# A change to a kernel

A Trainium2 kernel in raw Bass. Each change is traced through the code before it is run; then its result is given, and at the end why.

## The inputs

From the reference program:

~~~python
kernel_name = 'mk_metaformer_d1_conv_nchw128_r2_22f4ad'
~~~

The reference program's inputs, by name, type and shape:

~~~text
x: float32 [32, 64, 56, 56]
L0_conv_weight: float32 [64, 64, 3, 3]
L0_conv_gamma: float32 [64]
L0_conv_beta: float32 [64]
L0_conv_bn_mean: float32 [64]
L0_conv_bn_var: float32 [64]
L0_ffn_sigma: float32 [16]
L0_ffn_phi: float32 [2048, 16]
L0_ffn_M_u: float32 [4, 3, 64, 64]
L0_ffn_M_phi_plus: float32 [4, 16, 64, 64]
L0_ffn_M_phi_minus: float32 [4, 16, 64, 64]
L0_ffn_log_weights: float32 [4]
L0_ffn_gumbel: float32 [4]
~~~

## The kernel

This version passes the check below. Parts that the changes do not touch are left out, as marked.

~~~python
from contextlib import ExitStack
import numpy as np
import concourse.bass as bass
# ... lines 4 to 9 stand in the diff
AX = mybir.AxisListType.X
NIMG, CH, HGT, WID = 32, 64, 56, 56
TOK = HGT * WID
NBR = 4
KF, KU = 16, 3
PHI_LEN = 2048
NFFT = 4096
NA = 32
NB = TOK // NA
NSLOT = 64
NALPHA = 32
NROW = 2 * NSLOT
NUNIT = NSLOT // 2
NF = 2 * NALPHA
NK = 2 * KF + KU
KI = 64
KROWS = KI + NK
NPAIR = NIMG // 2
ZCOLS = NIMG * CH + NK
CROWS = 8
NCONV = HGT // CROWS
CW = CROWS * WID
ACH = 4
NTOK = NA // ACH
# ... lines 34 to 39 stand in the diff
    if s:
        return [s + 128 * al for al in range(NALPHA)]
    return [128 * al for al in range(16)] + [64 + 128 * al for al in range(16)]
def constants():
# ... lines 44 to 47 left out
    s2[0], s2[1] = 1.0, (-1.0) ** b
    for s in range(1, NSLOT):
        th = 2 * np.pi * s * b / 128
# ... lines 51 to 57 stand in the diff
        f = np.array(slot_frequencies(s))[None, :]
        th = 2 * np.pi * f * a / NFFT
        c, sn = np.cos(th), np.sin(th)
# ... lines 61 to 63 left out
        if s == 0:
# ... lines 65 to 70 left out
            g[:] = 0.0
            g[0, 0, :16], g[1, 0, :16] = ci[:16], -si[:16]
            g[0, 1, 16:], g[1, 1, 16:] = ci[16:], -si[16:]
# ... lines 74 to 88 stand in the diff
            ib[:, h, sl, :, :, :, h, sl, :] = inv[:, sl].transpose(0, 3, 1, 2, 4)
    inv = ib.reshape(NUNIT, 128, 4 * 128)
    center = np.kron(np.eye(2), np.eye(CH) - 1.0 / CH)
    t = (np.arange(NMASK) * MASKG)[None, :] + NA * b[:, None]
    mask = np.stack([t < (TOK >> i) for i in range(NBR)], -1)
# ... lines 94 to 100 stand in the diff
    return {k: np.ascontiguousarray(v, dtype=np.float32) for k, v in out.items()}
def rsqrt_steps(nc, link, y, v, t0, t1):
    link(nc.vector.tensor_scalar(t0.bitcast(I32), v.bitcast(I32), 1, None, ALU.logical_shift_right))
# ... lines 104 to 108 left out
RSQRT_STEPS = 2 + 3 * NEWTON
def two_by_two(eng, count, body, last_apart=0):
    body(0, 0, 1)
    body(1, 1, 1)
    with eng.Fori(1, (count - last_apart) // 2) as h:
        body(2 * h, 0, h + 1)
        body(2 * h + 1, 1, h + 1)
    for n in range(count - last_apart, count):
        body(n, n % 2, n // 2 + 1)
def known(n, *values):
    return isinstance(n, int) and n in values
def after_wait(eng, sem):
# ... lines 121 to 127 stand in the diff
        def sem(name):
            return own.enter_context(nc.semaphore(name))
        w_raw = sb("w_raw", [128, CH * 9])
        w_diag = sb("w_diag", [128, 9, 128])
        bn = sb("bn", [128, 16])
        mix = sb("mix", [128, 64])
# ... lines 134 to 138 left out
        mask_rs = sb("mask_rs", [128, NMASK, NB])
        sgn_a = sb("sgn_a", [KI, NA])
        phi = sb("phi", [KI, NA, KF])
# ... lines 142 to 157 stand in the diff
            for h in range(2):
                half = slice(CH * h, CH * h + CH)
                sp.dma_start(w_raw[half, :], d["weight"].rearrange("o i h w -> o (i h w)")).then_inc(loaded["conv"], 16)
                for n, name in enumerate(("gamma", "beta", "bn_mean", "bn_var")):
                    sp.dma_start(bn[half, n:n + 1], d[name].rearrange("(o a) -> o a", a=1)).then_inc(loaded["bn"], 16)
            sp.dma_start(keep["ident"][:], d["c_ident"]).then_inc(loaded["const"], 16)
            sp.dma_start(keep["center"][:], d["c_center"]).then_inc(loaded["const"], 16)
            sp.dma_start(phi[:], d["phi"].rearrange("(b a) k -> b a k", a=NA)).then_inc(loaded["phi"], 16)
            sp.dma_start(sig[:, 0, :], d["sigma"].partition_broadcast(KI)).then_inc(loaded["phi"], 16)
            sp.dma_start(sgn_a[:], d["c_sign_a"]).then_inc(loaded["phi"], 16)
            sp.dma_start(mix[:, 0:4], d["log_weights"].partition_broadcast(128)).then_inc(loaded["mix"], 16)
            sp.dma_start(mix[:, 4:8], d["gumbel"].partition_broadcast(128)).then_inc(loaded["mix"], 16)
            sp.dma_start(s1[:], d["c_step1"]).then_inc(loaded["mask"], 16)
# ... lines 171 to 197 stand in the diff
            act.wait_ge(step, 1)
            for h in range(2):
                half = slice(CH * h, CH * h + CH)
                nc.scalar.activation(w_diag[half, :, half], w_raw[half, :].rearrange("o (i t) -> o t i", t=9),
                                     ACT.Sign).then_inc(signed, 1)
            act.wait_ge(exp_in, 1)
            nc.scalar.activation(mix[:, 12:16], mix[:, 12:16], ACT.Exp).then_inc(exp_done, 1)
        @block.tensor
        def _(pe):
            pe.wait_ge(loaded["const"], 32)
            pe.wait_ge(signed, 2)
            for t in range(9):
                mm = nc.tensor.transpose(p_w[:, t // 4, 128 * (t % 4):128 * (t % 4) + 128], w_diag[:, t, :],
                                         keep["ident"][:])
            mm.then_inc(turned, 1)
            pe.wait_ge(filt_ready, 1)
            for c in range(4):
                nc.tensor.matmul(p_f[:, c, 0:8 * NK], s1[0:KI, :], filt[:, 8 * c:8 * c + 8, :],
                                 start=True, stop=True).then_inc(filt_dft, 1)
        @block.vector
        def _(dve):
            n = [0]
            def link(ins):
                n[0] += 1
                ins.then_inc(step, 1)
                dve.wait_ge(step, n[0])
            link(nc.vector.memset(w_diag[:], 0.0))
            link(nc.vector.memset(filt[:], 0.0))
            for k in range(KU):
                link(nc.vector.memset(filt[0:1, k, 2 * KF + k:2 * KF + k + 1], 1.0))
            dve.wait_ge(pow_done, 1)
# ... lines 229 to 234 stand in the diff
            dve.wait_ge(loaded["conv"], 32)
            link(nc.vector.tensor_reduce(bn[:, 4:5], w_raw[:], AX, ALU.add, apply_absolute_value=True))
            link(nc.vector.tensor_scalar(bn[:, 5:6], bn[:, 3:4], 1e-5, None, ALU.add))
            rsqrt_steps(nc, link, bn[:, 6:7], bn[:, 5:6], bn[:, 7:8], bn[:, 8:9])
            link(nc.vector.tensor_tensor(bn[:, 9:10], bn[:, 6:7], bn[:, 0:1], ALU.mult))
            link(nc.vector.scalar_tensor_tensor(keep["bn"][:, 0:1], bn[:, 4:5], 1.0 / (9 * CH), bn[:, 9:10],
                                                ALU.mult, ALU.mult))
            link(nc.vector.tensor_tensor(bn[:, 10:11], bn[:, 2:3], bn[:, 9:10], ALU.mult))
            link(nc.vector.tensor_tensor(keep["bn"][:, 1:2], bn[:, 1:2], bn[:, 10:11], ALU.subtract))
# ... lines 244 to 246 left out
            dve.wait_ge(loaded["mix"], 32)
            link(nc.vector.tensor_tensor(mix[:, 8:12], mix[:, 0:4], mix[:, 4:8], ALU.add))
            link(nc.vector.tensor_reduce(mix[:, 16:17], mix[:, 8:12], AX, ALU.max))
            nc.vector.tensor_scalar(mix[:, 12:16], mix[:, 8:12], mix[:, 16:17], None, ALU.subtract).then_inc(exp_in, 1)
            dve.wait_ge(exp_done, 1)
# ... lines 252 to 257 left out
            hard, soft, weight = mix[:, 32:36], mix[:, 20:24], mix[:, 36:40]
# ... lines 259 to 275 left out
            for g in range(NMASK):
                link(nc.vector.tensor_scalar(keep["step1"][:, g, :], s1[:], mask_cs[:, g:g + 1], None, ALU.mult))
                link(nc.vector.tensor_tensor(keep["last"][:, g, :], s2[:], mask_rs[:, g, :], ALU.mult))
            for c in range(4):
# ... lines 280 to 307 stand in the diff
        x1_t = sb("x1_t", [NB, NTOK, TW])
        u_t = [sb(f"u_t{i}", [NB, NTOK, TW]) for i in range(2)]
        sq2 = sb("sq2", [NB, NTOK, TW])
        z_sb = sb("z_sb", [NROW, NTOK, TW])
        st1 = sb("st1", [NB, 5, 64])
        st2 = sb("st2", [NB, 6, 64])
        pad = keep["pad"]
        p_cen = own.enter_context(nc.psum_tensor("p_cen", [128, 2, 512], F32))
# ... lines 316 to 322 stand in the diff
                "cen_ready", "conv_ready", "xt_ready", "rt_ready", "z_ready", "sign_done", "xt_copied", "xt_squared",
                "z_saved", "y_saved", "r_done", "sq2_done", "u_done", "ssq1_done", "x1_done", "u_centered",
                "rstd2_done", "x1_stored", "z_stored", "norm_step"))
        sp_turn = sem("sp_turn")
        x_pairs = d["x"].rearrange("(q i) c h w -> q (i c) (h w)", i=2)
        block = own.enter_context(nc.Block())
        @block.sync
        def _(sp):
            def load(q, slot):
                sp.dma_start(x_in[slot][:], x_pairs[q]).then_inc(x_loaded[slot], 16)
# ... lines 333 to 337 left out
            def body(q, slot, use):
# ... lines 339 to 343 left out
                if not known(q, NPAIR - 2, NPAIR - 1):
                    sp.wait_ge(xt_ready, NTOK * q + NTOK)
                    after_wait(sp, sp_turn)
# ... lines 347 to 354 stand in the diff
            store_z(NPAIR - 1)
            sp.wait_ge(x1_stored, 16 * NPAIR)
            sp.wait_ge(z_stored, 16 * NPAIR + 16)
        @block.tensor
        def _(pe):
# ... lines 360 to 368 left out
            def center(q, slot, use):
                pe.wait_ge(x_loaded[slot], 16 * use)
# ... lines 371 to 379 left out
            def body(q, slot, use):
# ... lines 381 to 383 left out
                for c in range(NTOK):
# ... lines 385 to 387 left out
                    for j in range(ACH):
                        a = ACH * c + j
                        mm = nc.tensor.matmul(p_xt[0:NB, c % 2, 128 * j:128 * j + 128], x[:, a:TOK:NA],
                                              keep["center"][:], start=True, stop=True)
                    mm.then_inc(xt_ready, 1)
                if not known(q, 0, 1):
                    step1(q - 2, slot, q)
                for c in range(NCONV):
# ... lines 396 to 398 left out
                    for t in range(9):
                        rows = slice(CROWS * c + t // 3, CROWS * c + t // 3 + CROWS)
                        mm = nc.tensor.matmul(p_conv[:, c % 2, 0:CW], keep["conv_w"][:, t, :],
                                              pad[:, rows, t % 3:t % 3 + WID], start=(t == 0), stop=(t == 8))
                    mm.then_inc(conv_ready, 1)
# ... lines 404 to 406 left out
                for c in range(NTOK):
                    if not (is_first(q) and c < 2):
                        pe.wait_ge(x1_done, NTOK * q + c - 1)
                    for j in range(ACH):
                        a = ACH * c + j
                        mm = nc.tensor.transpose(p_rt[0:NB, c % 2, 128 * j:128 * j + 128], conv_y[:, a:TOK:NA],
                                                 keep["ident"][:])
                    mm.then_inc(rt_ready, 1)
# ... lines 415 to 418 left out
        def _(act):
            def save_z(q):
                act.wait_ge(z_stored, 16 * q + 16)
                for c in range(NTOK):
                    act.wait_ge(z_ready, NTOK * q + c + 1)
                    nc.scalar.activation(z_sb[:, c, :], p_cen[:, c % 2, :], ACT.Copy).then_inc(z_saved, 1)
# ... lines 425 to 432 left out
            def body(q, slot, use):
# ... lines 434 to 437 left out
                for c in range(NTOK):
                    act.wait_ge(xt_ready, NTOK * q + c + 1)
                    nc.scalar.activation(xc_t[:, c, :], p_xt[0:NB, c % 2, :], ACT.Copy).then_inc(xt_copied, 1)
# ... lines 441 to 447 left out
                for c in range(NCONV):
                    act.wait_ge(conv_ready, NCONV * q + c + 1)
                    nc.scalar.activation(conv_y[:, CW * c:CW * c + CW], p_conv[:, c % 2, 0:CW], ACT.Identity,
                                         bias=keep["bn"][:, 1:2], scale=keep["bn"][:, 0:1]).then_inc(y_saved, 1)
# ... lines 452 to 458 left out
        def _(pool):
            def normed(q, slot):
                for c in range(4):
# ... lines 462 to 464 left out
                    nc.gpsimd.tensor_tensor(v, v, r, ALU.mult).then_inc(u_done, 1)
            def body(q, slot, use):
                for c in range(NCONV):
                    pool.wait_ge(y_saved, NCONV * q + c + 1)
                    v = conv_y[:, CW * c:CW * c + CW]
                    nc.gpsimd.tensor_tensor(v, v, x_in[slot][:, CW * c:CW * c + CW], ALU.add).then_inc(r_done, 1)
                if not is_first(q):
                    normed(q - 1, 1 - slot)
                for h in range(2):
# ... lines 474 to 479 stand in the diff
        def _(dve):
            STEPS2 = 2 + 1 + RSQRT_STEPS
            STEPS1 = 1 + RSQRT_STEPS + 2 + 2 + 1
# ... lines 483 to 493 left out
            def body(q, slot, use):
                first = is_first(q)
                base = 0 if first else STEPS1 + (q - 1) * (STEPS1 + 3 + RSQRT_STEPS)
                n = [0]
                def link(ins):
                    n[0] += 1
                    ins.then_inc(step, 1)
                    dve.wait_ge(step, base + n[0])
                for h in range(2):
                    dve.wait_ge(xt_squared, NTOK * q + 4 * h + 4)
                    nc.vector.tensor_reduce(st1[:, 0, 32 * h:32 * h + 32],
                                            sq1[:, 4 * h:4 * h + 4, :].rearrange("p c (g n) -> p (c g) n", n=CH),
                                            AX, ALU.add).then_inc(ssq1_done, 1)
# ... lines 507 to 519 left out
                for c in range(NTOK):
                    dve.wait_ge(rt_ready, NTOK * q + c + 1)
                    nc.vector.tensor_tensor(x1_t[:, c, :], xc_t[:, c, :], p_rt[0:NB, c % 2, :],
                                            ALU.add).then_inc(x1_done, 1)
# ... lines 524 to 531 left out
                for h in range(2):
                    shape = "p c (g n) -> p (c g) n"
                    nc.vector.tensor_tensor(
                        u_t[slot][:, 4 * h:4 * h + 4, :].rearrange(shape, n=CH),
                        x1_t[:, 4 * h:4 * h + 4, :].rearrange(shape, n=CH),
                        st2[:, 0, 32 * h:32 * h + 32].unsqueeze(2).to_broadcast([NB, 32, CH]),
# ... lines 538 to 543 stand in the diff
                n[0] += 1
                ins.then_inc(step, 1)
# ... lines 546 to 554 stand in the diff
        for _ in range(count):
            k = seen.get(stage, 0)
            seen[stage] = k + 1
# ... lines 558 to 561 left out
def chunks_until(u, p, engine=None):
    plan = unit_chunks()
    if isinstance(u, int):
        return sum(1 for w in range(u + 1) for stage, _, at in plan
                   if chunk_is_there(stage, w) and (w < u or at <= p) and engine in (None, at % 2))
    per_unit = sum(1 for _, _, at in plan if engine in (None, at % 2))
    missing = sum(1 for stage, _, at in plan if stage in TAIL and engine in (None, at % 2))
    return per_unit * u - missing + sum(1 for _, _, at in plan if at <= p and engine in (None, at % 2))
# ... lines 570 to 576 stand in the diff
            return own.enter_context(nc.sbuf_tensor(name, shape, dt))
# ... lines 578 to 584 stand in the diff
        y1 = sb("y1", [128, 16, 128])
# ... lines 586 to 592 stand in the diff
        inv_loaded = [sem(f"inv_loaded{i}") for i in range(2)]
# ... lines 594 to 599 stand in the diff
        block = own.enter_context(nc.Block())
        def out_of(stage, k, u_prev):
            def view(bank):
# ... lines 603 to 611 stand in the diff
                    return (y2[:, :, :, 16 * k:16 * k + 16].rearrange("p m h f -> p f h m"),
                            bank.rearrange("p (f h m) -> p f h m", h=2, m=16))
# ... lines 614 to 627 stand in the diff
                if not known(u, NUNIT - 1):
                    if not is_first(u):
                        sp.wait_ge(chunk_ready, chunks_until(u - 1, pos["mix", 3]))
                        after_wait(sp, sp_turn)
                    load(u + 1, 1 - slot)
                    if not is_first(u):
                        sp.wait_ge(chunk_ready, chunks_until(u, pos["inv", 3]))
# ... lines 635 to 640 left out
        def _(pool):
            def store(u):
                for e in range(2):
                    pool.wait_ge(saved[e], chunks_until(u + 1, pos["inv", 3], e))
                after_wait(pool, pool_turn)
                for h in range(2):
                    for s in range(2):
                        rows = slice(64 * h + 32 * s, 64 * h + 32 * s + 32)
                        nc.gpsimd.dma_start(w_units[u, s, h], wf[rows].rearrange("p r m e -> p r (m e)")).then_inc(w_stored, 16)
# ... lines 650 to 667 stand in the diff
        @block.tensor
        def _(pe):
            def unit(u, slot, use, head, tail):
# ... lines 671 to 680 stand in the diff
                        continue
                    bank_free(pe, u, p)
                    bank = ring[:, p % RING, :]
                    if stage == "x":
                        for i in range(8):
# ... lines 686 to 701 stand in the diff
                                mm = nc.tensor.matmul(bank[32 * j:32 * j + 32, 128 * i:128 * i + 128], xf[:, f, :],
                                                      hf[:, f, :, :].rearrange("p r e -> p (r e)"),
                                                      start=True, stop=True, tile_position=(0, 32 * j))
                    elif stage == "t1":
                        if k == 0:
                            all_saved(pe, u - 1, pos["mix", 3])
                        for i in range(4):
                            mm = nc.tensor.transpose(bank[:, 128 * i:128 * i + 128], y1[:, 4 * k + i, :], keep["ident"][:])
                    elif stage == "t2":
                        if k == 0:
                            all_saved(pe, u, pos["t1", 3])
                        for i in range(4):
# ... lines 714 to 723 stand in the diff
                                                  start=(r == 0), stop=(r == 1))
# ... lines 725 to 754 stand in the diff
            return own.enter_context(nc.sbuf_tensor(name, shape, dt))
        def sem(name):
            return own.enter_context(nc.semaphore(name))
# ... lines 758 to 760 left out
        p_out = own.enter_context(nc.psum_tensor("p_out", [128, 4, 512], F32))
        p_x1 = own.enter_context(nc.psum_tensor("p_x1", [128, 4, 512], F32))
        w_loaded = [sem(f"w_loaded{i}") for i in range(2)]
        out_stored = [sem(f"out_stored{i}") for i in range(2)]
        out_ready, x1_ready, x1_saved, summed = (sem(n) for n in ("out_ready", "x1_ready", "x1_saved", "out_summed"))
        sp_turn, pool_turn = sem("sp_turn"), sem("pool_turn")
        w_rows = d["w"].rearrange("r a i e -> r a (i e)")
        out_pairs = d["out"].rearrange("(q i) c h w -> q (i c) (h w)", i=2)
        BANKS = 4
# ... lines 770 to 775 left out
        def _(sp):
            def load(q, slot):
                sp.dma_start(w_in[slot][:], w_rows[:, :, bass.ds(q * 128, 128)]).then_inc(w_loaded[slot], 16)
                sp.dma_start(x1_in[slot][:].rearrange("p a n -> p (a n)"), d["x1"][q]).then_inc(w_loaded[slot], 16)
# ... lines 780 to 797 left out
        def _(pe):
            def body(q, slot, use):
                pe.wait_ge(w_loaded[slot], 32 * use)
                for c in range(NTOK):
                    if not (is_first(q) and c < BANKS):
                        pe.wait_ge(x1_saved, NTOK * q + c + 1 - BANKS)
                    for j in range(ACH):
                        mm = nc.tensor.transpose(p_x1[:, c % BANKS, NB * j:NB * j + NB], x1_in[slot][:, ACH * c + j, :],
                                                 keep["ident"][0:NB, 0:NB])
                    mm.then_inc(x1_ready, 1)
                    if not (is_first(q) and c < BANKS):
                        pe.wait_ge(summed, NTOK * q + c + 1 - BANKS)
                    for j in range(ACH):
                        a = ACH * c + j
                        mm = nc.tensor.matmul(p_out[:, c % BANKS, NB * j:NB * j + NB], w_in[slot][:, a, :],
                                              keep["last"][:, a // MASKG, :], start=True, stop=True)
                    mm.then_inc(out_ready, 1)
            two_by_two(pe, NPAIR, body)
        @block.scalar
        def _(act):
            def body(q, slot, use):
                if not known(q, 0, 1):
                    act.wait_ge(out_stored[slot], 16 * (use - 1))
                for c in range(NTOK):
                    act.wait_ge(x1_ready, NTOK * q + c + 1)
                    nc.scalar.activation(tokens(slot, c), view(p_x1[:, c % BANKS, :]), ACT.Copy).then_inc(x1_saved, 1)
            two_by_two(act, NPAIR, body)
        @block.vector
        def _(dve):
            def body(q, slot, use):
                for c in range(NTOK):
# ... lines 829 to 831 left out
                    nc.vector.tensor_tensor(to, view(p_out[:, c % BANKS, :]), to, ALU.add).then_inc(summed, 1)
            two_by_two(dve, NPAIR, body)
def build(nc, d):
# ... lines 835 to 837 left out
    with ExitStack() as ctx:
        def sb(name, shape, dt=F32):
            return ctx.enter_context(nc.sbuf_tensor(name, shape, dt))
        keep = {
            "ident": sb("ident", [128, 128]),
            "center": sb("center", [128, 128]),
            "bn": sb("bn_scale_bias", [128, 2]),
# ... lines 845 to 856 stand in the diff
    "x": "x", "L0_conv_weight": "weight", "L0_conv_gamma": "gamma", "L0_conv_beta": "beta",
    "L0_conv_bn_mean": "bn_mean", "L0_conv_bn_var": "bn_var", "L0_ffn_sigma": "sigma", "L0_ffn_phi": "phi",
# ... lines 859 to 874 left out
~~~

## The check

Each version is built for the chip and then run in the instruction-level simulator with its race detector on. The run must end, and the outputs must be finite and agree with the reference within bounds. A version can fail by a data race, a semaphore race, a deadlock, NaN or inf, wrong values, a read of memory that it has not written, or a refusal by the build. The simulator fills memory that was never written with NaN and refuses most reads of bytes that still belong to an earlier tile. The race detector takes semaphore waits and drains, with what follows from them, as order. Queue order serves between TensorE's matmuls and transposes, except in the row-tile case below; on another engine it does not order a compute instruction's write after an earlier compute instruction's read, whatever the distance. It also counts as data races, when nothing orders them, two engines on one PSUM bank and 32-partition quadrant, reads included; two matmuls from different row tiles of one tiling mode into one bank and quadrant; and two Pool instructions in which different Q7 cores both read or both write the same 16 partitions, the cores being counted from each operand's start partition. A wait on an engine's compute instruction covers its earlier compute instructions. Most reads of SBUF or PSUM bytes last written under another tensor's name are refused, padding included.

## Change 1, to the kernel above

~~~diff
--- before.py
+++ after.py
@@ -4,6 +4,7 @@
 from concourse import mybir
 F32 = mybir.dt.float32
 BF16 = mybir.dt.bfloat16
+F16 = mybir.dt.float16
 I32 = mybir.dt.int32
 ALU = mybir.AluOpType
 ACT = mybir.ActivationFunctionType
@@ -34,6 +35,10 @@
 TW = ACH * 2 * CH
 MASKG = 8
 NMASK = NA // MASKG
+ROWS_A = (NBR - 1) * NK
+ROWS_B = NK
+HALF_TOP = 14
+EXPONENT = 0x7F800000
 RSQRT_MAGIC = 0x5F3759DF
 NEWTON = 3
 def slot_frequencies(s):
@@ -51,7 +56,7 @@
         s1[:, 2 * s], s1[:, 2 * s + 1] = np.cos(th), -np.sin(th)
         s2[2 * s], s2[2 * s + 1] = np.cos(th), -np.sin(th)
     a = np.arange(NA)[:, None]
-    fwd = np.zeros((NUNIT, 2, 2, NA, 3, 2, 2, NALPHA))
+    fwd = np.zeros((NUNIT, 2, 2, NA, 2, 2, NALPHA))
     inv = np.zeros((NUNIT, 2, 2, 2, NALPHA, NA))
     for s in range(NSLOT):
         u, sl = divmod(s, 2)
@@ -74,15 +79,9 @@
             g[0, 0, 0] = 1.0 / NFFT
             g[1, 0, 0] = (-1.0) ** a[:, 0] / NFFT
         x = np.array([[re_re, re_im], [im_re, im_im]])
-        first, second = x.copy(), np.stack([x[:, 1], -x[:, 0]], 1)
-        if s == 0:
-            first[:, 1, :, 0] = 0.0
-            second[:, 0, :, 0] = 0.0
-            second[:, 1, :, 0] = -x[:, 1, :, 0]
-        for n, m in enumerate((x, first, second)):
-            fwd[u, sl, :, :, n, :, sl] = m.transpose(0, 2, 1, 3)
+        fwd[u, sl, :, :, :, sl] = x.transpose(0, 2, 1, 3)
         inv[u, sl] = g
-    fwd = fwd.reshape(NUNIT, 128, 3 * 128)
+    fwd = fwd.reshape(NUNIT, 128, 128)
     ib = np.zeros((NUNIT, 2, 2, NALPHA, 2, 2, 2, 2, NA))
     for h in range(2):
         for sl in range(2):
@@ -94,7 +93,12 @@
     mask_col = mask.reshape(NB, NMASK * NBR)
     mask_row = np.broadcast_to(mask.transpose(1, 2, 0).reshape(1, -1), (128, NMASK * NBR * NB))
     sign_a = np.broadcast_to((-1.0) ** np.arange(NA), (KI, NA))
+    eye = np.tile(np.eye(NK), (NBR, 1))
+    select = np.zeros((NBR * NK, KROWS))
+    select[:, 0:NK], select[:, KI:KROWS] = eye, -eye
+    branch = np.repeat(np.eye(NBR), NK, 0)
     out = {
+        "c_select": select, "c_branch": branch,
         "c_step1": s1, "c_step_last": s2, "c_fwd": fwd, "c_inv": inv, "c_center": center,
         "c_ident": np.eye(128), "c_mask_col": mask_col, "c_mask_row": mask_row, "c_sign_a": sign_a,
     }
@@ -121,7 +125,7 @@
     eng.sem_inc(sem, 1)
 def is_first(n):
     return known(n, 0)
-def prepare(nc, ctx, d, keep):
+def prepare(nc, d, keep):
     with ExitStack() as own:
         def sb(name, shape, dt=F32):
             return own.enter_context(nc.sbuf_tensor(name, shape, dt))
@@ -142,16 +146,15 @@
         sig = sb("sig", [KI, 3, KF])
         filt = sb("filt", [KI, NA, NK])
         filt_z = sb("filt_z", [NROW, NA, NK])
-        m_raw = sb("m_raw", [KROWS, 2, CH * CH])
-        m_acc = sb("m_acc", [KROWS, CH * CH])
+        select = [sb("select_a", [ROWS_A, KROWS]), sb("select_b", [ROWS_B, KROWS])]
+        branch = [sb("branch_a", [ROWS_A, NBR]), sb("branch_b", [ROWS_B, NBR])]
         p_w = own.enter_context(nc.psum_tensor("p_w", [128, 4, 512], F32))
         p_f = own.enter_context(nc.psum_tensor("p_f", [128, 4, 512], F32))
-        loaded = {n: sem("loaded_" + n) for n in ("conv", "bn", "mix", "mask", "phi", "const")}
-        m_loaded = [sem(f"m_loaded{i}") for i in range(2)]
+        loaded = {n: sem("loaded_" + n) for n in ("conv", "bn", "mix", "mask", "phi", "const", "sel")}
         zeroed, signed, turned = sem("zeroed"), sem("signed"), sem("turned")
-        m_zeroed, pow_done, exp_in, exp_done = sem("m_zeroed"), sem("pow_done"), sem("exp_in"), sem("exp_done")
-        step, m_used, filt_ready, filt_dft, filt_saved, filt_stored = (
-            sem(n) for n in ("prep_step", "m_used", "filt_ready", "filt_dft", "filt_saved", "filt_stored"))
+        pow_done, exp_in, exp_done = sem("pow_done"), sem("exp_in"), sem("exp_done")
+        step, filt_ready, filt_dft, filt_saved, filt_stored = (
+            sem(n) for n in ("prep_step", "filt_ready", "filt_dft", "filt_saved", "filt_stored"))
         block = own.enter_context(nc.Block())
         @block.sync
         def _(sp):
@@ -171,27 +174,29 @@
             sp.dma_start(s2[:], d["c_step_last"]).then_inc(loaded["mask"], 16)
             sp.dma_start(mask_col[:], d["c_mask_col"]).then_inc(loaded["mask"], 16)
             sp.dma_start(mask_row[:].rearrange("p g i b -> p (g i b)"), d["c_mask_row"]).then_inc(loaded["mask"], 16)
-            sp.wait_ge(m_zeroed, 1)
+            sp.dma_start(select[0][:], d["c_select"][0:ROWS_A, :]).then_inc(loaded["sel"], 16)
+            sp.dma_start(select[1][:], d["c_select"][ROWS_A:ROWS_A + ROWS_B, :]).then_inc(loaded["sel"], 16)
+            sp.dma_start(branch[0][:], d["c_branch"][0:ROWS_A, :]).then_inc(loaded["sel"], 16)
+            sp.dma_start(branch[1][:], d["c_branch"][ROWS_A:ROWS_A + ROWS_B, :]).then_inc(loaded["sel"], 16)
+            x_pairs = d["x"].rearrange("(q i) c h w -> q (i c) (h w)", i=2)
+            for q in range(2):
+                sp.dma_start(keep["x_in"][q][:], x_pairs[q]).then_inc(keep["x_loaded"][q], 16)
             for i in range(NBR):
-                if i >= 2:
-                    sp.wait_ge(m_used, i - 1)
-                for at in (0, KI):
-                    for row, n, src in ((0, KF, d["M_plus"]), (KF, KF, d["M_minus"]), (2 * KF, KU, d["M_u"])):
-                        sp.dma_start(m_raw[at + row:at + row + n, i % 2, :],
-                                     src[i].rearrange("k d e -> k (d e)")).then_inc(m_loaded[i % 2], 16)
+                tile, base = (keep["m_raw"][0], i * NK) if i < NBR - 1 else (keep["m_raw"][1], 0)
+                for row, n, src in ((0, KF, d["M_plus"]), (KF, KF, d["M_minus"]), (2 * KF, KU, d["M_u"])):
+                    sp.dma_start(tile[base + row:base + row + n, :],
+                                 src[i].rearrange("k d e -> k (d e)")).then_inc(keep["m_loaded"], 16)
             sp.wait_ge(filt_saved, 4)
             sp.dma_start(d["z"][:, :, NIMG * CH:ZCOLS], filt_z[:]).then_inc(filt_stored, 16)
             sp.wait_ge(filt_stored, 16)
         @block.gpsimd
         def _(pool):
-            nc.gpsimd.memset(m_raw[:], 0.0).then_inc(m_zeroed, 1)
             nc.gpsimd.memset(sig[:, 1, :], 0.25).then_inc(zeroed, 1)
             pool.wait_ge(zeroed, 1)
             pool.wait_ge(loaded["phi"], 48)
             nc.gpsimd.tensor_tensor(sig[:, 2, :], sig[:, 0, :], sig[:, 1, :], ALU.pow).then_inc(pow_done, 1)
-            nc.gpsimd.memset(keep["mt"][:], 0.0).then_inc(m_zeroed, 1)
-            nc.gpsimd.memset(keep["pad"][:], 0.0).then_inc(m_zeroed, 1)
-            nc.gpsimd.memset(keep["vmov"][:], 0.0).then_inc(m_zeroed, 1)
+            nc.gpsimd.memset(keep["pad"][:], 0.0)
+            nc.gpsimd.memset(keep["peaks"][:], 0.0).then_inc(zeroed, 1)
         @block.scalar
         def _(act):
             act.wait_ge(loaded["conv"], 32)
@@ -229,6 +234,9 @@
             link(nc.vector.tensor_tensor(filt[:, :, 0:KF], phi[:], sig[:, 2:3, :].to_broadcast([KI, NA, KF]), ALU.mult))
             link(nc.vector.tensor_tensor(filt[:, :, KF:2 * KF], filt[:, :, 0:KF],
                                          sgn_a[:].unsqueeze(2).to_broadcast([KI, NA, KF]), ALU.mult))
+            dve.wait_ge(zeroed, 2)
+            link(nc.vector.tensor_reduce(keep["peaks"][0:KI, 2:3], filt[:, :, 0:KF], mybir.AxisListType.XY,
+                                         ALU.max, apply_absolute_value=True))
             dve.wait_ge(loaded["mask"], 64)
             nc.vector.memset(bn[:, 15:16], 0.0).then_inc(filt_ready, 1)
             dve.wait_ge(loaded["bn"], 128)
@@ -280,28 +288,19 @@
                 dve.wait_ge(filt_dft, c + 1)
                 nc.vector.tensor_copy(filt_z[:, 8 * c:8 * c + 8, :].rearrange("p a k -> p (a k)"),
                                       p_f[:, c, 0:8 * NK]).then_inc(filt_saved, 1)
-            for i in range(NBR):
-                dve.wait_ge(m_loaded[i % 2], 96 * (i // 2 + 1))
-                if i == 0:
-                    ins = nc.vector.tensor_scalar(m_acc[:], m_raw[:, 0, :], weight[0:KROWS, 0:1], None, ALU.mult)
-                else:
-                    dve.wait_ge(m_used, i)
-                    ins = nc.vector.scalar_tensor_tensor(m_acc[:], m_raw[:, i % 2, :], weight[0:KROWS, i:i + 1],
-                                                         m_acc[:], ALU.mult, ALU.add)
-                ins.then_inc(m_used, 1)
-            dve.wait_ge(m_used, NBR)
-            dve.wait_ge(m_zeroed, 4)
-            link(nc.vector.tensor_copy(keep["mt"][0:NK, :, 0:CH],
-                                       m_acc[0:NK, :].rearrange("k (d e) -> k e d", e=CH)))
-            link(nc.vector.tensor_scalar(keep["mt"][KI:KROWS, :, CH:2 * CH],
-                                         m_acc[KI:KROWS, :].rearrange("k (d e) -> k e d", e=CH), -1.0, None, ALU.mult))
+            dve.wait_ge(loaded["sel"], 64)
+            for t, rows in enumerate((ROWS_A, ROWS_B)):
+                link(nc.vector.tensor_tensor(branch[t][:], branch[t][:], weight[0:rows, :], ALU.mult))
+                link(nc.vector.tensor_reduce(keep["w_row"][0:rows, t:t + 1], branch[t][:], AX, ALU.add))
+                link(nc.vector.tensor_scalar(keep["select"][t][:], select[t][:], keep["w_row"][0:rows, t:t + 1], None,
+                                             ALU.mult))
 def norm_and_convolve(nc, d, keep):
     with ExitStack() as own:
         def sb(name, shape, dt=F32):
             return own.enter_context(nc.sbuf_tensor(name, shape, dt))
         def sem(name):
             return own.enter_context(nc.semaphore(name))
-        x_in = [sb(f"x_in{i}", [128, TOK]) for i in range(2)]
+        x_in, x_loaded = keep["x_in"], keep["x_loaded"]
         conv_y = sb("conv_y", [128, TOK])
         xc_t = sb("xc_t", [NB, NTOK, TW])
         sq1 = sb("sq1", [NB, NTOK, TW])
@@ -316,7 +315,7 @@
         p_conv = own.enter_context(nc.psum_tensor("p_conv", [128, 2, 512], F32))
         p_xt = own.enter_context(nc.psum_tensor("p_xt", [128, 2, 512], F32))
         p_rt = own.enter_context(nc.psum_tensor("p_rt", [128, 2, 512], F32))
-        x_loaded = [sem(f"x_loaded{i}") for i in range(2)]
+        peaks_done, row_peak_done = sem("peaks_done"), sem("row_peak_done")
         (cen_ready, conv_ready, xt_ready, rt_ready, z_ready, sign_done, xt_copied, xt_squared, z_saved, y_saved,
          r_done, sq2_done, u_done, ssq1_done, x1_done, u_centered, rstd2_done, x1_stored, z_stored, step) = (
             sem(n) for n in (
@@ -347,8 +346,6 @@
                     sp.wait_ge(r_done, NCONV * q + NCONV)
                     after_wait(sp, sp_turn)
                     load(q + 2, slot)
-            load(0, 0)
-            load(1, 1)
             sp.sem_inc(z_stored, 16)
             two_by_two(sp, NPAIR, body, last_apart=2)
             store_z(NPAIR - 2)
@@ -474,6 +471,8 @@
                     pool.wait_ge(u_centered, 2 * q + h + 1)
                     v = u_t[slot][:, 4 * h:4 * h + 4, :]
                     nc.gpsimd.tensor_tensor(sq2[:, 4 * h:4 * h + 4, :], v, v, ALU.mult).then_inc(sq2_done, 1)
+            pool.wait_ge(peaks_done, 2)
+            nc.gpsimd.partition_all_reduce(keep["peak"][:], keep["peaks"][:], 128, bass.bass_isa.ReduceOp.max)
             two_by_two(pool, NPAIR, body)
             normed(NPAIR - 1, (NPAIR - 1) % 2)
         @block.vector
@@ -538,6 +537,17 @@
                         ALU.subtract).then_inc(u_centered, 1)
                 assert n[0] == STEPS1 - 0 + (0 if first else 3 + RSQRT_STEPS), n[0]
             STEPS1 = 1 + RSQRT_STEPS + 2 + 3
+            dve.wait_ge(keep["m_loaded"], 16 * 3 * NBR)
+            for t, rows in enumerate((ROWS_A, ROWS_B)):
+                row_peak, w_row = keep["row_peak"][0:rows, t:t + 1], keep["w_row"][0:rows, t:t + 1]
+                nc.vector.tensor_reduce(row_peak, keep["m_raw"][t][:], AX, ALU.max,
+                                        apply_absolute_value=True).then_inc(row_peak_done, 1)
+                dve.wait_ge(row_peak_done, 2 * t + 1)
+                nc.vector.scalar_tensor_tensor(row_peak, row_peak, w_row, w_row, ALU.mult,
+                                               ALU.mult).then_inc(row_peak_done, 1)
+            for t, rows in enumerate((ROWS_A, ROWS_B)):
+                dve.wait_ge(row_peak_done, 4)
+                nc.vector.tensor_copy(keep["peaks"][0:rows, t:t + 1], keep["row_peak"][0:rows, t:t + 1]).then_inc(peaks_done, 1)
             two_by_two(dve, NPAIR, body)
             n = [STEPS1 + (NPAIR - 1) * (STEPS1 + 3 + RSQRT_STEPS)]
             def link(ins):
@@ -546,9 +556,10 @@
                 dve.wait_ge(step, n[0])
             rstd2(NPAIR - 1, link)
             nc.vector.tensor_copy(st2[:, 4, 0:1], st2[:, 3, 0:1]).then_inc(rstd2_done, 1)
-PLAN = [("x", 4), ("h", 4), ("t1", 4), ("h", 4), ("t2", 4), ("h", 8), ("inv", 4), ("mix", 4)]
+PLAN = [("x", 4), ("t1", 1), ("h", 2), ("t1", 2), ("h", 2), ("t1", 1), ("h", 2), ("t2", 2), ("h", 2), ("t2", 2),
+        ("inv", 4), ("mix", 4)]
 TAIL = ("t1", "t2", "inv")
-RING = 6
+RING = 7
 def unit_chunks():
     seen, out = {}, []
     for stage, count in PLAN:
@@ -570,7 +581,7 @@
 def mix_frequencies(nc, d, keep):
     chunks = unit_chunks()
     NCH = len(chunks)
-    assert NCH % RING == 0 and NCH % 2 == 0 and RING % 2 == 0
+    assert NCH % RING == 0 and NCH % 2 == 0
     pos = {(s, k): p for s, k, p in chunks}
     with ExitStack() as own:
         def sb(name, shape, dt=F32):
@@ -578,7 +589,7 @@
         def sem(name):
             return own.enter_context(nc.semaphore(name))
         z_in = [sb(f"z_in{i}", [128, ZCOLS]) for i in range(2)]
-        fwd = [sb(f"fwd{i}", [128, 3, 128]) for i in range(2)]
+        fwd = [sb(f"fwd{i}", [128, 128]) for i in range(2)]
         inv = [sb(f"inv{i}", [128, 4, 128]) for i in range(2)]
         xf = sb("xf", [128, NF, NIMG])
         hf = sb("hf", [128, NF, 2, CH])
@@ -586,7 +597,9 @@
         y2 = sb("y2", [128, 16, 2, NF])
         yt = sb("yt", [128, 2, 16, CH])
         wf = sb("wf", [128, 2, 16, CH])
-        vmov = keep["vmov"]
+        v_mov = [sb(f"v_mov{i}", [KROWS, NF], F16) for i in range(2)]
+        m_sta = [sb(f"m_sta{i}", [KROWS, CH, 128], F16) for i in range(2)]
+        sc = sb("sc", [128, 12])
         ring = own.enter_context(nc.psum_tensor("ring", [128, RING, 512], F32))
         p_v = own.enter_context(nc.psum_tensor("p_v", [128, 512], F32))
         z_loaded = [sem(f"z_loaded{i}") for i in range(2)]
@@ -594,6 +607,11 @@
         chunk_ready, v_ready, v_saved, w_stored, w_free = (
             sem(n) for n in ("chunk_ready", "v_ready", "v_saved", "w_stored", "w_free"))
         sp_turn, pool_turn = sem("sp_turn"), sem("pool_turn")
+        m_ready, m_zeroed, v_high, scaled, scale_step, reals_done = (
+            sem(n) for n in ("m_ready", "m_zeroed", "v_high", "scaled", "scale_step", "reals_done"))
+        m_saved = [sem("m_high_saved"), sem("m_low_saved")]
+        M_CHUNKS = CH * CH // 512
+        DCH = 512 // CH
         saved = [sem("saved_by_act"), sem("saved_by_dve")]
         z_units = d["z"].rearrange("(u r) a c -> u (r a) c", r=4)
         w_units = d["w"].rearrange("(u s r) a (h m) e -> u s h a r (m e)", s=2, r=2, h=2)
@@ -603,9 +621,6 @@
                 if stage == "x":
                     return (xf[:, :, 8 * k:8 * k + 8].rearrange("p f i -> p i f"),
                             bank.rearrange("p (i f) -> p i f", f=NF))
-                if stage == "h":
-                    return (hf[:, :, :, 4 * k:4 * k + 4].rearrange("p f r e -> p e r f"),
-                            bank.rearrange("p (e r f) -> p e r f", r=2, f=NF))
                 if stage == "mix":
                     return y1[:, 4 * k:4 * k + 4, :].rearrange("p f n -> p (f n)"), bank
                 if stage == "t1":
@@ -614,14 +629,14 @@
                 if stage == "t2":
                     return (yt[:, :, 4 * k:4 * k + 4, :].rearrange("p r m e -> p m r e"),
                             bank.rearrange("p (m r e) -> p m r e", r=2, e=CH))
-                r, g = divmod(k, 2)
+                g, r = divmod(k, 2)
                 return wf[:, r, 8 * g:8 * g + 8, :].rearrange("p m e -> p (m e)"), bank
             return view
         @block.sync
         def _(sp):
             def load(u, slot):
                 sp.dma_start(z_in[slot][:], z_units[u]).then_inc(z_loaded[slot], 16)
-                sp.dma_start(fwd[slot][:].rearrange("p n f -> p (n f)"), d["c_fwd"][u]).then_inc(z_loaded[slot], 16)
+                sp.dma_start(fwd[slot][:], d["c_fwd"][u]).then_inc(z_loaded[slot], 16)
             def load_inv(u, slot):
                 sp.dma_start(inv[slot][:].rearrange("p n f -> p (n f)"), d["c_inv"][u]).then_inc(inv_loaded[slot], 16)
             def body(u, slot, use):
@@ -650,18 +665,24 @@
                 pool.wait_ge(w_stored, 64 * (u + 1))
                 pool.sem_inc(w_free, 1)
             pool.sem_inc(w_free, 1)
+            for part in m_sta:
+                nc.gpsimd.memset(part[:].rearrange("k e n -> k (e n)").bitcast(F32), 0.0).then_inc(m_zeroed, 1)
+            for part in v_mov:
+                nc.gpsimd.memset(part[:].bitcast(F32), 0.0).then_inc(m_zeroed, 1)
             store(0)
             with pool.Fori(1, NUNIT - 1) as u:
                 store(u)
             store(NUNIT - 1)
         def bank_free(eng, u, p):
             if not isinstance(u, int):
-                eng.wait_ge(saved[p % 2], chunks_until(u, p, p % 2) - RING // 2)
+                w, at = (u, p - RING) if p >= RING else (u - 1, p - RING + NCH)
+                eng.wait_ge(saved[at % 2], chunks_until(w, at, at % 2))
                 return
             before = [(w, at) for w in range(u + 1) for stage, _, at in chunks
                       if chunk_is_there(stage, w) and at % RING == p % RING and (w < u or at < p)]
             if before:
-                eng.wait_ge(saved[p % 2], chunks_until(*before[-1], p % 2))
+                w, at = before[-1]
+                eng.wait_ge(saved[at % 2], chunks_until(w, at, at % 2))
         def all_saved(eng, u, p):
             for e in range(2):
                 eng.wait_ge(saved[e], chunks_until(u, p, e))
@@ -671,10 +692,10 @@
                 if head:
                     pe.wait_ge(z_loaded[slot], 32 * use)
                     if not is_first(u):
-                        pe.wait_ge(v_saved, u)
+                        pe.wait_ge(v_saved, 2 * u)
                     lhs = z_in[slot][:, NIMG * CH:ZCOLS]
-                    nc.tensor.matmul(p_v[0:NK, 0:128], lhs, fwd[slot][:, 1, :], start=True, stop=True)
-                    nc.tensor.matmul(p_v[KI:KROWS, 0:128], lhs, fwd[slot][:, 2, :], start=True,
+                    nc.tensor.matmul(p_v[0:NK, 0:NF], lhs, fwd[slot][:, 0:NF], start=True, stop=True)
+                    nc.tensor.matmul(p_v[KI:KROWS, 0:NF], lhs, fwd[slot][:, NF:2 * NF], start=True,
                                      stop=True).then_inc(v_ready, 1)
                 for stage, k, p in chunks:
                     if not (tail if stage in TAIL else head):
@@ -686,16 +707,19 @@
                             z = z_in[slot][:, CH * (8 * k + i):CH * (8 * k + i) + CH]
                             for r in range(2):
                                 mm = nc.tensor.matmul(bank[CH * r:CH * r + CH, NF * i:NF * i + NF], z,
-                                                      fwd[slot][:, 0, NF * r:NF * r + NF], start=True, stop=True)
+                                                      fwd[slot][:, NF * r:NF * r + NF], start=True, stop=True)
                     elif stage == "h":
                         if k == 0:
-                            pe.wait_ge(v_saved, u + 1)
-                        for i in range(4):
-                            mm = nc.tensor.matmul(bank[:, 128 * i:128 * i + 128], keep["mt"][:, 4 * k + i, :],
-                                                  vmov[:], start=True, stop=True)
+                            pe.wait_ge(v_saved, 2 * u + 2)
+                        for i in range(8):
+                            for n, (m, v) in enumerate(((0, 0), (0, 1), (1, 0))):
+                                mm = nc.tensor.matmul(bank[:, NF * i:NF * i + NF], m_sta[m][:, 8 * k + i, :],
+                                                      v_mov[v][:], start=(n == 0), stop=(n == 2))
                     elif stage == "mix":
                         if k == 0:
-                            all_saved(pe, u, pos["h", 15])
+                            all_saved(pe, u, pos["h", 7])
+                            if is_first(u):
+                                pe.wait_ge(reals_done, 3)
                         for i in range(4):
                             for j in range(4):
                                 f = 16 * k + 4 * i + j
@@ -714,10 +738,11 @@
                             mm = nc.tensor.transpose(bank[:, 128 * i:128 * i + 128],
                                                      y2[:, 4 * k + i, :, :].rearrange("p h f -> p (h f)"), keep["ident"][:])
                     else:
+                        g, r_out = divmod(k, 2)
+                        if r_out == 0:
+                            all_saved(pe, u, pos["t2", 2 * g + 1])
                         if k == 0:
-                            all_saved(pe, u, pos["t2", 3])
                             pe.wait_ge(inv_loaded[1 - slot], 16 * (use if slot else use - 1))
-                        r_out, g = divmod(k, 2)
                         for r in range(2):
                             mm = nc.tensor.matmul(bank, inv[1 - slot][:, 2 * r + r_out, :],
                                                   yt[:, r, 8 * g:8 * g + 8, :].rearrange("p m e -> p (m e)"),
@@ -725,30 +750,109 @@
                     mm.then_inc(chunk_ready, 1)
             def body(u, slot, use):
                 unit(u, slot, use, True, not is_first(u))
+            for c in range(M_CHUNKS):
+                if c >= RING:
+                    for e in range(2):
+                        pe.wait_ge(m_saved[e], 2 * (c - RING + 1))
+                for t in range(2):
+                    mm = nc.tensor.matmul(ring[0:KROWS, c % RING, :], keep["select"][t][:],
+                                          keep["m_raw"][t][:, 512 * c:512 * c + 512], start=(t == 0), stop=(t == 1))
+                mm.then_inc(m_ready, 1)
+            for e in range(2):
+                pe.wait_ge(m_saved[e], 2 * M_CHUNKS)
             two_by_two(pe, NUNIT, body)
             unit(NUNIT, 0, NUNIT // 2 + 1, False, True)
+        def m_part(n, copy_of, c):
+            at = KI * copy_of
+            return (m_sta[n][at:at + NK, :, CH * copy_of + DCH * c:CH * copy_of + DCH * c + DCH]
+                    .rearrange("k e d -> k d e"),
+                    ring[at:at + NK, c % RING, :].rearrange("k (d e) -> k d e", e=CH))
         def saver(eng, which, copy):
             def unit(u, head, tail):
                 if head and which:
                     eng.wait_ge(v_ready, u + 1)
-                    copy(vmov[0:NK, :], p_v[0:NK, 0:128])
-                    copy(vmov[KI:KROWS, :], p_v[KI:KROWS, 0:128]).then_inc(v_saved, 1)
+                    for at in (0, KI):
+                        nc.vector.tensor_scalar(v_mov[0][at:at + NK, :], p_v[at:at + NK, 0:NF],
+                                                sc[at:at + NK, V_SCALE:V_SCALE + 1], None, ALU.mult).then_inc(v_high, 1)
+                    eng.wait_ge(v_high, 2 * u + 2)
+                    for at in (0, KI):
+                        nc.vector.scalar_tensor_tensor(v_mov[1][at:at + NK, :], p_v[at:at + NK, 0:NF],
+                                                       sc[at:at + NK, V_SCALE:V_SCALE + 1], v_mov[0][at:at + NK, :],
+                                                       ALU.mult, ALU.subtract).then_inc(v_saved, 1)
                 for stage, k, p in chunks:
                     if p % 2 != which or not (tail if stage in TAIL else head):
                         continue
                     eng.wait_ge(chunk_ready, chunks_until(u, p))
+                    bank = ring[:, p % RING, :]
                     if stage == "inv" and k < 2:
                         eng.wait_ge(w_free, u)
-                    dst, src = out_of(stage, k, u)(ring[:, p % RING, :])
-                    copy(dst, src).then_inc(saved[which], 1)
-            two_by_two(eng, NUNIT, lambda u, slot, use: unit(u, True, not is_first(u)))
-            unit(NUNIT, False, True)
+                    if stage == "h":
+                        src = bank.rearrange("p (e f) -> p e f", f=NF)
+                        e8 = slice(8 * k, 8 * k + 8)
+                        copy(hf[:, :, 0, e8].rearrange("p f e -> p e f"), src)
+                        copy(hf[0:CH, :, 1, e8].rearrange("p f e -> p e f"), src[CH:2 * CH], -1.0)
+                        copy(hf[CH:2 * CH, :, 1, e8].rearrange("p f e -> p e f"), src[0:CH]).then_inc(saved[which], 1)
+                    else:
+                        dst, src = out_of(stage, k, u)(bank)
+                        copy(dst, src).then_inc(saved[which], 1)
+                if is_first(u) and head and which:
+                    for e in range(2):
+                        eng.wait_ge(saved[e], chunks_until(u, pos["h", 7], e))
+                    nc.vector.tensor_scalar(hf[CH:2 * CH, 0, 1, :], hf[CH:2 * CH, 0, 0, :], -1.0, None,
+                                            ALU.mult).then_inc(reals_done, 1)
+                    nc.vector.memset(hf[0:CH, 0, 1, :], 0.0).then_inc(reals_done, 1)
+                    eng.wait_ge(reals_done, 1)
+                    nc.vector.memset(hf[CH:2 * CH, 0, 0, :], 0.0).then_inc(reals_done, 1)
+            return unit
+        M_SCALE, V_SCALE, UNSCALE = 8, 9, 10
         @block.scalar
         def _(act):
-            saver(act, 0, lambda dst, src: nc.scalar.activation(dst, src, ACT.Copy))
+            def copy(dst, src, scale=1.0):
+                return nc.scalar.activation(dst, src, ACT.Copy, scale=scale)
+            act.wait_ge(m_zeroed, 2)
+            act.wait_ge(scaled, 1)
+            for c in range(M_CHUNKS):
+                act.wait_ge(m_ready, c + 1)
+                for copy_of in range(2):
+                    dst, src = m_part(0, copy_of, c)
+                    nc.scalar.activation(dst, src, ACT.Copy, scale=sc[KI * copy_of:KI * copy_of + NK, M_SCALE:M_SCALE + 1]
+                                         ).then_inc(m_saved[0], 1)
+            unit = saver(act, 0, copy)
+            two_by_two(act, NUNIT, lambda u, slot, use: unit(u, True, not is_first(u)))
+            unit(NUNIT, False, True)
         @block.vector
         def _(dve):
-            saver(dve, 1, lambda dst, src: nc.vector.tensor_copy(dst, src))
+            def copy(dst, src, scale=None):
+                if scale is None:
+                    return nc.vector.tensor_copy(dst, src)
+                return nc.vector.tensor_scalar(dst, src, scale, None, ALU.mult)
+            n = [0]
+            def link(ins):
+                n[0] += 1
+                ins.then_inc(scale_step, 1)
+                dve.wait_ge(scale_step, n[0])
+            link(nc.vector.tensor_tensor(sc[:, 0:1], keep["peak"][:, 0:1], keep["peak"][:, 1:2], ALU.max))
+            link(nc.vector.tensor_scalar(sc[:, 1:2], keep["peak"][:, 2:3], float(PHI_LEN), 1.0, ALU.mult, ALU.max))
+            link(nc.vector.tensor_scalar(sc[:, 0:1], sc[:, 0:1], 2.0 * NBR, 1e-30, ALU.mult, ALU.max))
+            link(nc.vector.tensor_scalar(sc[:, 2:4].bitcast(I32), sc[:, 0:2].bitcast(I32), EXPONENT, None,
+                                         ALU.bitwise_and))
+            link(nc.vector.tensor_scalar(sc[:, 8:10].bitcast(I32), sc[:, 2:4].bitcast(I32), -1.0,
+                                         float((2 * 127 + HALF_TOP) << 23), ALU.mult, ALU.add))
+            nc.vector.memset(sc[:, 11:12], 0.0).then_inc(scaled, 1)
+            link(nc.vector.scalar_tensor_tensor(sc[:, 10:11], sc[:, 2:3], 2.0 ** (-2 * HALF_TOP), sc[:, 3:4],
+                                                ALU.mult, ALU.mult))
+            link(nc.vector.tensor_scalar(keep["last"][:], keep["last"][:], sc[:, UNSCALE:UNSCALE + 1], None, ALU.mult))
+            dve.wait_ge(m_zeroed, 4)
+            for c in range(M_CHUNKS):
+                dve.wait_ge(m_saved[0], 2 * c + 2)
+                for copy_of in range(2):
+                    dst, src = m_part(1, copy_of, c)
+                    nc.vector.scalar_tensor_tensor(dst, src, sc[KI * copy_of:KI * copy_of + NK, M_SCALE:M_SCALE + 1],
+                                                   m_part(0, copy_of, c)[0], ALU.mult, ALU.subtract
+                                                   ).then_inc(m_saved[1], 1)
+            unit = saver(dve, 1, copy)
+            two_by_two(dve, NUNIT, lambda u, slot, use: unit(u, True, not is_first(u)))
+            unit(NUNIT, False, True)
 def finish(nc, d, keep):
     with ExitStack() as own:
         def sb(name, shape, dt=F32):
@@ -845,12 +949,20 @@
             "conv_w": sb("conv_w", [128, 9, 128], BF16),
             "step1": sb("step1_masked", [NB, NMASK, NROW]),
             "last": sb("last_masked", [NROW, NMASK, NB]),
-            "mt": sb("mix_stationary", [KROWS, CH, 128]),
-            "vmov": sb("filters_moving", [KROWS, 128]),
+            "m_raw": [sb("m_raw_a", [ROWS_A, CH * CH]), sb("m_raw_b", [ROWS_B, CH * CH])],
+            "select": [sb("select_weighted_a", [ROWS_A, KROWS]), sb("select_weighted_b", [ROWS_B, KROWS])],
+            "w_row": sb("w_row", [ROWS_A, 2]),
+            "row_peak": sb("row_peak", [ROWS_A, 2]),
+            "peaks": sb("peaks", [128, 3]),
+            "peak": sb("peak", [128, 3]),
+            "m_loaded": ctx.enter_context(nc.semaphore("m_loaded")),
             "pad": sb("signs_padded", [128, HGT + 2, WID + 2], BF16),
         }
-        prepare(nc, ctx, d, keep)
-        norm_and_convolve(nc, d, keep)
+        with ExitStack() as early:
+            keep["x_in"] = [early.enter_context(nc.sbuf_tensor(f"x_in{i}", [128, TOK], F32)) for i in range(2)]
+            keep["x_loaded"] = [early.enter_context(nc.semaphore(f"x_loaded{i}")) for i in range(2)]
+            prepare(nc, d, keep)
+            norm_and_convolve(nc, d, keep)
         mix_frequencies(nc, d, keep)
         finish(nc, d, keep)
 _INS = {
~~~

### Trace

1. Hunks in diff order.
- Constants `F16`, `ROWS_A`=105, `ROWS_B`=35, `HALF_TOP`, `EXPONENT`. `c_fwd` shrinks from 3x128 to 128 columns. `c_select` [140,99] and `c_branch` [140,4] are added.
- `prepare`: the `m_raw`/`m_acc` blending goes. Added are DMAs of select/branch (`loaded["sel"]`), `x_in` and `keep["m_raw"]` (`m_loaded`), a memset of `peaks`, a filter-peak reduce, and weighted `select`.
- `norm_and_convolve`: `x_in` comes from `keep`; added are row peaks on VectorE and `partition_all_reduce` on Pool.
- `PLAN` reordered, `RING` 6 to 7; `bank_free` and `inv` order change.
- `mix_frequencies`: fp16 `m_sta`, `v_mov`, scale tile `sc`, a prologue through `ring`, three-pass `h`, the saver's three `h` copies, and a fix of frequency 0 with `reals_done`.
- `build`: new `keep` tiles, scope `early`.

2. Host constants. `fwd[u, sl, :, :, :, sl]` has shape (2, 32, 2, 32), as does `x.transpose(0, 2, 1, 3)`. Columns 0:64 are real and 64:128 imaginary, which is how `fwd[slot][:, 0:NF]` and `[:, NF:2 * NF]` are read. Consistent.

3. `prepare`, semaphore `zeroed`: the Pool memset of `sig` gives 1, the `peaks` memset gives 2. `dve.wait_ge(zeroed, 2)` precedes the write to `peaks[0:KI, 2:3]`. The `pad` memset has no increment, but it stands before the `peaks` memset, whose increment covers it.

4. `loaded["sel"]`: four DMAs of 16 make 64, matching `dve.wait_ge(loaded["sel"], 64)`. The removed waits on `m_zeroed` and `m_used` guarded only buffers that are gone (`mt`, `m_acc`, the old `m_raw`) and `vmov`, `pad`; `pad` stays, covered in step 3. `w_row[0:35, 1:2]` is the only part of column 1 written and read.

5. `x_in` and `x_loaded`: is a second load left? `load(0, 0)` and `load(1, 1)` are removed, so each slot gets 16 once, and `pe.wait_ge(x_loaded[slot], 16 * use)` with `use`=1 is met by the early DMA. The names stay alive through both phases in `early`.

6. Row peaks. `m_loaded` receives 4 x 3 x 16 = 192, the awaited `16 * 3 * NBR`. `row_peak_done` runs 1, 2, 3, 4 on VectorE with waits at 1, 3, 4. The copies bring `peaks_done` to 2, which Pool awaits before the all-reduce. The product uses `w_row` twice; the lines forming `weight` are partly left out, so whether that squared weight bounds the peak is not settled here.

7. Space. `keep` is about 47,280 bytes per partition. The convolution phase adds 25,088 + 12,544 + 7 x 16,384 + 2,816 = 155,136, so about 202,400 of about 212,800. The mix phase adds about 128,600. PSUM in the mix phase is 7 + 1 = 8 banks. All fit.

8. The ring. `PLAN` sums to 28 = 4 x 7, even, so the assert holds. Positions: x 0-3, t1 4, h 5-6, t1 7-8, h 9-10, t1 11, h 12-13, t2 14-15, h 16-17, t2 18-19, inv 20-23, mix 24-27. Seven is odd, so a bank's previous user has the other parity. The new `saved[at % 2]` with `(u, p - 7)` or `(u - 1, p + 21)` names that engine correctly, and the integer branch does the same.

9. Prologue. `M_CHUNKS`=8. At c=7 TensorE waits for both `m_saved` at 2, meaning chunk 0 is read by both engines. VectorE reads bank c only after `m_saved[0]` >= 2c+2, so ScalarE has left that bank. ScalarE waits `m_zeroed` 2 and VectorE 4, so the zero rows 35-63 of `m_sta` and `v_mov` are written before TensorE reads them. `scaled` is raised after `sc[:, 8:10]` is linked. No cycle in this part.

10. `v_mov`: `v_ready` u+1, then `v_high` 2u+2, then `v_saved` 2u+2. TensorE waits 2u before rewriting `p_v` and 2u+2 before `h`. The counts agree.

11. `h` arithmetic: bank rows 0:64 hold Hre and rows 64:128 hold -Him. The copies give hf r=0 as (Hre, -Him) and r=1 as (Him, Hre), the complex product. At f=0 the fix sets lower r=1 to H2048, upper r=1 to 0 and lower r=0 to 0, as the old `first`/`second` did. The values are right provided the fix runs.

12. When does the fix run? In `saver`, `if is_first(u) and head and which:` stands at the indentation of `for stage, k, p in chunks:`, so it follows the whole loop. For unit 0 with `which`=1, the loop on VectorE takes the odd head chunks: x at 1, 3; h at 5, 9, 13, 17; and mix at 25, 27. The condition `tail if stage in TAIL else head` keeps mix, since `TAIL` is ("t1", "t2", "inv").

13. The wait at mix 25: `eng.wait_ge(chunk_ready, chunks_until(u, p))`. With u=0 the tail chunks do not exist (TensorE is called with `not is_first(u)` as tail), so the count is 4 x + 8 h + mix 24 + mix 25 = 14.

14. TensorE in unit 0: after 4 x and 8 h chunks `chunk_ready` is 12. At mix k=0, position 24, it meets `all_saved(pe, u, pos["h", 7])`, which passes, then `pe.wait_ge(reals_done, 3)`.

15. Can anything else raise `reals_done`? Only the three instructions of the fix carry it, all on VectorE behind the loop of step 12. VectorE's instruction stream is in order, so it sits at `chunk_ready` >= 14. TensorE sits at `reals_done` >= 3, with `chunk_ready` at 12 and nobody else incrementing it. ScalarE waits at mix 24 for 13. The three engines stop, and Pool and SP wait behind them. Is `is_first` perhaps false here? `body(0, 0, 1)` passes the integer 0, so both conditions hold. The cycle is certain.

16. Remaining: `inv` uses `divmod(k, 2)` as (g, r) on both sides, and waits for t2 2g+1 before reading yt rows 8g:8g+8. That matches.

17. Weighing: the printed lines before this point show ordered accesses and fitting space. Unseen support for `partition_all_reduce` and operand checks remains a small build risk. The fault of steps 12-15 is independent of schedule and strikes in unit 0 of the frequency phase. The forecast is a deadlock between TensorE and VectorE on `reals_done` and `chunk_ready`.

Verdict before the run: it deadlocks (chance of passing: 3 in 100).

### Result

The version deadlocked.

~~~text
DeadlockException: Deadlock detected!
simulate(): machine quiescent with 54 timeline(s) still parked — deadlock:
  core 0 I-3160: parked on SemWait { wait: SyncWait { sync_type: semaphore, id: 148, ant_name: Some("chunk_ready"), wait_mode: sem_ge_imm, wait_value: Some(16), wait_reg: None }, receive_overhead_ns: 0 }
  core 0 I-3249: parked on SemWait { wait: SyncWait { sync_type: semaphore, id: 163, ant_name: Some("saved_by_act"), wait_mode: sem_ge_imm, wait_value: Some(20), wait_reg: None }, receive_overhead_ns: 8 }
  core 0 I-3597: parked on SemWait { wait: SyncWait { sync_type: semaphore, id: 160, ant_name: Some("reals_done"), wait_mode: sem_ge_imm, wait_value: Some(3), wait_reg: None }, receive_overhead_ns: 29 }
[cut]
~~~

## Trying a fix

Steps 12 to 15 found this fault. The printed line with `reals_done` at 3 is TensorE's wait before mix 0; `chunk_ready` 16 is SP's in unit 1, `saved_by_act` 20 Pool's in `store(0)`. VectorE's wait for 14 falls in the cut part. The correction must precede VectorE's mix waits.

~~~diff
--- before.py
+++ after.py
@@ -796,12 +796,12 @@
                         dst, src = out_of(stage, k, u)(bank)
                         copy(dst, src).then_inc(saved[which], 1)
-                if is_first(u) and head and which:
-                    for e in range(2):
-                        eng.wait_ge(saved[e], chunks_until(u, pos["h", 7], e))
-                    nc.vector.tensor_scalar(hf[CH:2 * CH, 0, 1, :], hf[CH:2 * CH, 0, 0, :], -1.0, None,
-                                            ALU.mult).then_inc(reals_done, 1)
-                    nc.vector.memset(hf[0:CH, 0, 1, :], 0.0).then_inc(reals_done, 1)
-                    eng.wait_ge(reals_done, 1)
-                    nc.vector.memset(hf[CH:2 * CH, 0, 0, :], 0.0).then_inc(reals_done, 1)
+                    if is_first(u) and which and (stage, k) == ("h", 7):
+                        for e in range(2):
+                            eng.wait_ge(saved[e], chunks_until(u, pos["h", 7], e))
+                        nc.vector.tensor_scalar(hf[CH:2 * CH, 0, 1, :], hf[CH:2 * CH, 0, 0, :], -1.0, None,
+                                                ALU.mult).then_inc(reals_done, 1)
+                        nc.vector.memset(hf[0:CH, 0, 1, :], 0.0).then_inc(reals_done, 1)
+                        eng.wait_ge(reals_done, 1)
+                        nc.vector.memset(hf[CH:2 * CH, 0, 0, :], 0.0).then_inc(reals_done, 1)
             return unit
         M_SCALE, V_SCALE, UNSCALE = 8, 9, 10
~~~

The last `h` chunk is at position 17, which is odd, so VectorE reaches the correction right after saving it. Its waits need only `h` chunks that TensorE has issued and ScalarE can save without `reals_done`. TensorE then gets its 3 before mix 0. Semaphore totals and memory stay the same. What remains is a race or a wrong value in the later units, which the deadlock kept from running; the ring, `hf` and `yt` orders recount cleanly. Chance of passing: 86 in 100.

The patched version passed the check.

The run confirms that the cycle is gone and that no second fault shows in the check; the patched version was not run on a chip. The patch cures the fault by order alone and gives up no part of the change. The forecast's "need only `h` chunks" is false: `chunks_until(0, 17, e)` gives 6 per engine, 2 x and 4 h chunks. All of these precede TensorE's wait, so the argument stands.

## Why change 1 failed

The rule comes from the code: a wait is met only if its increments do not stand, in their own engine's stream, behind a wait on what the waiting engine issues later. Before the change, frequency 0 was handled by the packing in `fwd`, and mix had no wait on `reals_done`.

A chip would hang too (not run): the semaphore values cannot be met on any schedule, and the Trainium skill on debugging hangs lists an unsatisfiable set of semaphore waits as a cause.

The trace in hindsight. Steps 12 to 15 decided it, and the parked waits agree with them.

Step 8 is false in "a bank's previous user has the other parity": in unit 0 the tail chunks are absent, so chunk 26 follows 12 and chunk 27 follows 13, same parity. The conclusion stands, since the code indexes `saved[at % 2]`.

Step 6 left the weight open on left-out lines, and the pass shows only that the scale served for the check's inputs. Step 11's match with the old `first` and `second` follows from printed lines; only that the imaginary column at frequency 0 holds H2048 rests on left-out lines in `constants`. The patched version keeps those parts, `partition_all_reduce` included, so the build doubt in step 17 is settled.

To carry over. When a consumer gains a wait on a fix-up done by another engine, check that the fix-up stands in that engine's stream before any wait on what the consumer produces afterwards; a block placed after a loop rather than inside it can close a cycle.
